# A change to a kernel

A Trainium2 kernel in raw Bass. Each change is traced through the code before it is run; then its result is given, and at the end why.

## The inputs

From the reference program:

~~~python
kernel_name = 'mk_recurrent_d1_jaxref_r8_d7aa6b'
~~~

The reference program's inputs, by name, type and shape:

~~~text
L0_attn_x: float32 [16, 512, 128]
L0_attn_conv_w: float32 [128, 1, 4]
L0_attn_conv_b: float32 [128]
L0_attn_W_r: float32 [128, 128]
L0_attn_b_r: float32 [128]
L0_attn_W_i: float32 [128, 128]
L0_attn_b_i: float32 [128]
L0_attn_log_a: float32 [128]
L0_attn_W_out: float32 [128, 128]
L0_attn_gamma: float32 [128]
L0_ffn_wqkv: float32 [2, 128, 1536]
L0_ffn_q_scale: float32 [2, 64]
L0_ffn_k_scale: float32 [2, 64]
L0_ffn_wo: float32 [2, 512, 128]
L0_ffn_ln_g: float32 [2, 128]
L0_ffn_ln_b: float32 [2, 128]
L0_ffn_w1: float32 [2, 128, 682]
L0_ffn_b1: float32 [2, 682]
L0_ffn_w2: float32 [2, 341, 128]
L0_ffn_b2: float32 [2, 128]
~~~

## The kernel

This version passes the check below. Parts that the changes do not touch are left out, as marked.

~~~python
from contextlib import ExitStack
import numpy as np
import concourse.bass as bass
from concourse import mybir
F32 = mybir.dt.float32
BF16 = mybir.dt.bfloat16
F32R = mybir.dt.float32r
ALU = mybir.AluOpType
ACT = mybir.ActivationFunctionType
AX = mybir.AxisListType.X
NB, L, D = 16, 512, 128
TPB = L // 128
NT = NB * TPB
DEPTH, HEADS, DH, WIN = 2, 8, 64, 64
# ... lines 15 to 22 left out
def program(nc, d, out):
    ctx = ExitStack()
    with ctx:
# ... lines 26 to 37 left out
        tabl = sb("tabl", [128, 2, TPB, 2, DH])
        cols = sb("cols", [128, 32])
        gam = sb("gam", [128, 128])
        idf = sb("idf", [128, 128])
# ... lines 42 to 50 left out
        ro = sb("ro", [128, NB, TPB])
# ... lines 52 to 63 left out
        ps = ctx.enter_context(nc.psum_tensor("ps", [128, 8, 512], F32))
# ... lines 65 to 79 left out
        one, eps_ln, eps_rms, ln2x8, mln2 = (cst[:, i:i + 1] for i in range(5))
# ... lines 81 to 97 left out
        def seq(buf, b):
            return buf[:, b * L:(b + 1) * L]
        def tiles(buf):
            return buf.rearrange("p (t d) -> p t d", t=TPB)
        def heads(buf):
            return buf.rearrange("p (h e) -> p h e", e=DH)
# ... lines 104 to 109 stand in the diff
            sem(n_) for n_ in ("s_idf", "s_tab", "s_qks", "s_mask", "s_wts", "s_w1", "s_w2", "s_gam", "s_wq1", "s_hsh", "s_h2", "s_xa"))
        s_wq0 = [sem(f"s_wq0{c}") for c in range(3)]
        s_vlo = [sem(f"s_vlo{t}") for t in range(TPB)]
        s_vhi = [sem(f"s_vhi{t}") for t in range(TPB)]
        s_out = [sem("s_out0"), sem("s_out1")]
        s_qkv, s_vm, s_sim, s_tpq, s_tpk, s_tpp, s_av = (
            sem(n_) for n_ in ("s_qkv", "s_vm", "s_sim", "s_tpq", "s_tpk", "s_tpp", "s_av"))
        s_wo, s_mu, s_va, s_tx, s_mmo, s_ug, s_ua, s_y, s_gr, s_gi, s_te, s_b1 = (
            sem(n_) for n_ in ("s_wo", "s_mu", "s_va", "s_tx", "s_mmo", "s_ug", "s_ua", "s_y", "s_gr", "s_gi", "s_te", "s_b1"))
        s_sq, s_rr0, s_rr, s_PT, s_v, s_qk, s_o, s_e = (
            sem(n_) for n_ in ("s_sq", "s_rr0", "s_rr", "s_PT", "s_v", "s_qk", "s_o", "s_e"))
        s_x, s_sqh, s_rv, s_rs, s_ln0, s_ln, s_ez, s_lnu, s_whi, s_hnhi, s_gl, s_r, s_ti = (
            sem(n_) for n_ in ("s_x", "s_sqh", "s_rv", "s_rs", "s_ln0", "s_ln", "s_ez", "s_lnu", "s_whi",
                               "s_hnhi", "s_gl", "s_r", "s_ti"))
        s_dec, s_rt0, s_rt, s_osq, s_rms0, s_rms, s_s, s_th = (
            sem(n_) for n_ in ("s_dec", "s_rt0", "s_rt", "s_osq", "s_rms0", "s_rms", "s_s", "s_th"))
        s_cst, s_tabm, s_nmr, s_t2, s_ss0, s_ss, s_nm, s_rd, s_kt, s_wlo = (
            sem(n_) for n_ in ("s_cst", "s_tabm", "s_nmr", "s_t2", "s_ss0", "s_ss", "s_nm", "s_rd", "s_kt", "s_wlo"))
        s_bn, s_st, s_dcy, s_dk, s_xadd, s_hc, s_hn, s_b1g, s_gh, s_oa = (
            sem(n_) for n_ in ("s_bn", "s_st", "s_dcy", "s_dk", "s_xadd", "s_hc", "s_hn", "s_b1g", "s_gh", "s_oa"))
        s_hxf, s_xf, s_cv, s_xi, s_a2n, s_hs, s_osum, s_eg, s_em, s_eo = (
            sem(n_) for n_ in ("s_hxf", "s_xf", "s_cv", "s_xi", "s_a2n", "s_hs", "s_osum", "s_eg", "s_em", "s_eo"))
        s_zero, s_nrm, s_add, s_tn, s_pn, s_hi, s_h, s_hnlo, s_a2, s_in = (
            sem(n_) for n_ in ("s_zero", "s_nrm", "s_add", "s_tn", "s_pn", "s_hi", "s_h", "s_hnlo", "s_a2", "s_in"))
        def tensor(e):
            def mm(o, lhsT, rhs, start=True, stop=True):
                return e.matmul(o, lhsT, rhs, start=start, stop=stop, skip_group_check=True)
            def ln_turn(b, bank):
                e.wait_ge(s_nrm, b + 1)
                for t in range(TPB):
                    k = e.transpose(ps[:, bank, t * 128:(t + 1) * 128], xnb[:, t * 128:(t + 1) * 128], idf[:])
                k.then_inc(s_tx, 1)
# ... lines 142 to 144 left out
                return k
            def qk_proj(l, i):
                b, t = divmod(i, TPB)
                n = l * NT + i
                if i == 0:
                    e.wait_ge(s_wlo, 4 * l + 2)
# ... lines 151 to 157 stand in the diff
                n = l * NT + i
                b, t = divmod(i, TPB)
                if i == 0:
                    e.wait_ge(s_wlo, 4 * l + 3)
                if i >= 4:
                    e.wait_ge(s_o, n - 3)
                elif i:
# ... lines 165 to 178 stand in the diff
                e.wait_ge(s_kt, min(n + 2, l * NT + NT))
                for g in range(8):
                    if g % 4 == 0:
                        e.wait_ge(s_pn, 2 * n + g // 4 + 1)
                    k = e.transpose(ps[:, 5 + g // 4, (g % 4) * 128:(g % 4 + 1) * 128], P[:, g, :], idf[:])
                k.then_inc(s_tpp, 1)
            def turn_qk(l, i):
                n = l * NT + i
                c0 = tq[i % 2]
                e.wait_ge(s_tn, n + 1)
# ... lines 189 to 199 stand in the diff
                e.wait_ge(s_kt, n + 1)
                if n == 0:
                    e.wait_ge(s_mask, 48)
                if n:
                    e.wait_ge(s_e, 2 * n)
                for hh, (p, _) in enumerate(HALF):
# ... lines 206 to 216 left out
            def attend(l, i):
                n = l * NT + i
                b, t = divmod(i, TPB)
                m = l * NB + b
                e.wait_ge(s_PT, n + 1)
                e.wait_ge(s_vhi[t], 16 * (m + 1))
                if t:
                    e.wait_ge(s_vlo[t], 16 * (m + 1))
                else:
                    e.wait_ge(s_zero, l + 1)
                if i + 3 < NT:
                    e.wait_ge(s_v, n + 4)
                else:
                    e.wait_ge(s_o, n)
                for c in range(4):
                    for w in range(2):
                        for hh in range(2):
                            V = Vn if w else Vs
                            h = 2 * c + hh
                            k = mm(ps[64 * hh:64 * hh + 64, 7, c * 128 + w * 64:c * 128 + w * 64 + 64],
                                   V[:, t, h * DH:(h + 1) * DH], PT[:, 4 * hh + c, 64 * w:64 * w + 64])
                k.then_inc(s_av, 1)
            def proj(l, b, u, bank):
                for c in range(4):
                    k = mm(ps[:, bank, 0:256], wo[:, l, c, :], oT[:, c, u * 256:u * 256 + 256], c == 0, c == 3)
                k.then_inc(s_wo, 1)
            def mean(l, b, bank):
                e.wait_ge(s_h2, 32 * (l * NB + b + 1))
                mm(ps[:, bank, :], avg[:], h2[:]).then_inc(s_mu, 1)
            def var(l, b, bank):
                e.wait_ge(s_sqh, l * NB + b + 1)
# ... lines 248 to 254 stand in the diff
                k.then_inc(s_b1, 1)
            def rec_out(b, bank):
                e.wait_ge(s_hs, b + 1)
                a = seq(A, b)
                for t in range(TPB):
                    k = mm(ps[:, bank, t * 128:(t + 1) * 128], a[:, t * 128:(t + 1) * 128], wr[:, 2, :])
                k.then_inc(s_mmo, 1)
            def up(l, b):
# ... lines 263 to 270 left out
                for j, (o, n) in enumerate(CH):
                    if b:
                        e.wait_ge(s_gl, 3 * (m - 1) + j + 1)
                    elif j < 2:
                        e.wait_ge(s_e, 2 * (l + 1) * NT - 1 + j)
                    else:
                        e.wait_ge(s_PT, (l + 1) * NT)
                    three(3 + j, HID + o, n).then_inc(s_ug, 1)
# ... lines 279 to 289 stand in the diff
                if b == 0:
                    e.wait_ge(s_w2, 16 * (l + 1))
                if b:
                    e.wait_ge(s_xf, m)
                for j, (o, n) in enumerate(CH):
                    e.wait_ge(s_hxf, 3 * m + j + 1)
                    k = mm(ps[:, 6, :], w2[0:n, j, :], hxf[0:n, b % 2, j, :], j == 0, j == 2)
                k.then_inc(s_y, 1)
# ... lines 298 to 304 stand in the diff
                    e.wait_ge(s_rv, NB)
                else:
                    e.wait_ge(s_ti, b)
                mm(ps[:, 7, :], wr[:, 0, :], cv[b % 2]).then_inc(s_gr, 1)
            def gates2(b):
                e.wait_ge(s_r, b + 1)
                mm(ps[:, 7, :], wr[:, 1, :], cv[b % 2]).then_inc(s_gi, 1)
            def end_turn(b):
                e.wait_ge(s_xf, NB + b + 1)
                if b == 0:
                    e.wait_ge(s_rv, 2 * NB)
# ... lines 316 to 318 left out
                for t in range(TPB):
                    k = e.transpose(ps[:, 7, t * 128:(t + 1) * 128], x[:, t * 128:(t + 1) * 128], idf[:])
                k.then_inc(s_te, 1)
            e.wait_ge(s_idf, 16)
            ln_turn(0, 2)
            qk_proj(0, 0)
            for l in range(DEPTH):
                if l:
                    e.wait_ge(s_ti, NB)
                for i in range(NT + 4):
                    if 0 < i < NT:
                        qk_proj(l, i)
                    if l and i == 2:
# ... lines 332 to 375 stand in the diff
                    if i == NT + 3:
                        bias1(l)
                for b in range(NB + 3):
                    if b < NB:
                        up(l, b)
                    if l == 0 and b == NB:
                        e.wait_ge(s_hxf, 3 * NB)
                        qk_proj(1, 0)
                    if 0 <= b - 1 < NB:
                        if l == 0 and b != 3:
                            gates(b - 1)
                        down(l, b - 1)
                        if l == 0 and b == 3:
# ... lines 389 to 397 stand in the diff
                        mean(l, NB - 1, 7)
                    if b == 2:
                        if l == 0:
                            e.wait_ge(s_ti, 2)
                        var(l, NB - 1, 7)
                    if l and 0 <= b - 2 < NB:
                        end_turn(b - 2)
        def scalar(e):
            act = e.activation
            def ln_root(b):
                e.wait_ge(s_st, b + 1)
                act(rst[:], mv[:, :, 1], ACT.Ln, bias=eps_ln).then_inc(s_ln0, 1)
                e.wait_ge(s_ln0, b + 1)
                act(rst[:], rst[:], ACT.Exp, scale=-0.5).then_inc(s_ln, 1)
            def ln_keep(b, bank):
                e.wait_ge(s_tx, b + 1)
                act(seq(X, b), ps[:, bank, :], ACT.Copy).then_inc(s_x, 1)
            def rec_decay(b):
                act(seq(B, b), seq(B, b), ACT.Exp, scale=half, bias=half).then_inc(s_dec, 1)
            def rec_root2(b):
                w = wk[b % 2]
                e.wait_ge(s_a2n, b + 1)
                act(w, w, ACT.Ln, bias=one).then_inc(s_rt0, 1)
                e.wait_ge(s_rt0, b + 1)
                act(w, w, ACT.Exp, scale=0.5, bias=mln2).then_inc(s_rt, 1)
            def rec_square(b, bank):
                e.wait_ge(s_oa, b + 1)
# ... lines 425 to 437 stand in the diff
                    k = act(a, a, ACT.Copy, scale=ro[:, b, t:t + 1])
                k.then_inc(s_s, 1)
            def log_var(l, b, bank):
                m = l * NB + b
                e.wait_ge(s_va, m + 1)
                act(rsd[:], ps[:, bank, :], ACT.Ln, bias=eps_ln).then_inc(s_rv, 1)
            def root_var(l, b):
                m = l * NB + b
                e.wait_ge(s_rv, m + 1)
                act(rsd[:], rsd[:], ACT.Exp, scale=-0.5).then_inc(s_rs, 1)
            def square_hc(l, b):
                m = l * NB + b
                e.wait_ge(s_hc, m + 1)
                if m:
                    e.wait_ge(s_hn, m)
                act(rsd[:], sq[:], ACT.Square).then_inc(s_sqh, 1)
            def square(l, i):
# ... lines 455 to 458 left out
                act(heads(sqk[:]), ps[:, 0:2, :].rearrange("p i (h e) -> p (i h) e", e=DH), ACT.Square).then_inc(s_sq, 1)
            def norm_rt(l, i):
# ... lines 461 to 464 left out
                act(rr[:], ss[:], ACT.Ln, scale=65536.0).then_inc(s_rr0, 1)
                e.wait_ge(s_rr0, n + 1)
                act(rr[:], rr[:], ACT.Exp, scale=-0.5, bias=ln2x8).then_inc(s_rr, 1)
# ... lines 468 to 473 left out
            def exps(l, i, s):
# ... lines 475 to 480 left out
                for g in range(4 * s, 4 * s + 4):
                    k = act(P[:, g, :], ps[:, 3 + s, (g % 4) * 128:(g % 4 + 1) * 128], ACT.Exp,
                            bias=nm[:, g:g + 1], accum_out=den[:, g:g + 1])
# ... lines 484 to 495 left out
            def keep_q(l, i):
                n = l * NT + i
                e.wait_ge(s_tpq, n + 1)
# ... lines 499 to 501 left out
            def keep_o(l, i):
                n = l * NT + i
                b, t = divmod(i, TPB)
                m = l * NB + b
                e.wait_ge(s_av, n + 1)
                if b:
                    e.wait_ge(s_wo, 2 * (m - 1) + t // 2 + 1)
                act(oT[:, :, t * 128:(t + 1) * 128], ps[:, 7, :].rearrange("p (c q) -> p c q", c=4),
                    ACT.Copy).then_inc(s_o, 1)
# ... lines 511 to 516 left out
            def gelu(l, b, j):
# ... lines 518 to 523 left out
                act(gl[j][0:n, :], ps[0:n, 3 + j, :], ACT.Gelu, bias=b1g[0:n, 1, j:j + 1]).then_inc(s_gl, 1)
            def gates(b):
                e.wait_ge(s_gr, b + 1)
                e.wait_ge(s_hnlo, b + 1)
                act(seq(B, b), ps[:, 7, :], ACT.Tanh, scale=0.5, bias=hbr).then_inc(s_r, 1)
            def gates2(b):
# ... lines 530 to 532 left out
                act(ti[b % 2], ps[:, 7, :], ACT.Tanh, scale=0.5, bias=hbi).then_inc(s_ti, 1)
            def end_turn(b):
# ... lines 535 to 537 left out
                act(ge[b % 2], ps[:, 7, :], ACT.Tanh, scale=0.5).then_inc(s_th, 1)
# ... lines 539 to 547 left out
            e.wait_ge(s_wq0[2], 16)
            act(wqkv[:, 0, 1024:1536], wraw[:, 1024:1536], ACT.Copy).then_inc(s_whi, 1)
            for l in range(DEPTH):
                if l:
                    e.preload_act_table_set(ATTN)
# ... lines 553 to 591 stand in the diff
                        e.wait_ge(s_dcy, 1)
                        act(ez, ax, ACT.Exp, scale=-1.0).then_inc(s_ez, 1)
                    if l == 0 and i == 1:
                        e.wait_ge(s_dcy, 2)
                        act(lnu, u, ACT.Ln).then_inc(s_lnu, 1)
                    if i == NT + 2:
                        e.wait_ge(s_tpk, (l + 1) * NT)
# ... lines 599 to 606 stand in the diff
                    if b < NB:
                        for j in range(3):
                            gelu(l, b, j)
                    if l == 0 and 3 <= b < 6:
                        c = b - 3
# ... lines 612 to 624 left out
                    if l and b < NB:
                        rec_scale(b)
                    if b == 1:
                        square_hc(l, NB - 1)
                    if b == 2:
# ... lines 630 to 636 stand in the diff
            def ts(o, a, s1, s2, op0, op1):
                return e.tensor_scalar(o, a, s1, s2, op0, op1)
            def ts1(o, a, s1, op0):
                return e.tensor_scalar(o, a, s1, None, op0)
            def set_decay(part):
                if part == 0:
                    e.wait_ge(s_mask, 48)
                    ts1(nx, LA, -1.0, ALU.mult).then_inc(s_dk, 1)
# ... lines 645 to 647 left out
                if part == 1:
# ... lines 649 to 655 left out
                if part == 2:
                    e.wait_ge(s_lnu, 1)
                    e.wait_ge(s_dk, 3)
                    e.scalar_tensor_tensor(dd, dd, ru, lnu, ALU.mult, ALU.add).then_inc(s_dk, 1)
# ... lines 660 to 662 left out
                    ts1(half, dd, -4.0, ALU.mult)
                    ts1(hbr, BR, 0.5, ALU.mult)
                    ts1(hbi, BI, 0.5, ALU.mult)
# ... lines 666 to 677 left out
            def ln_shift(b):
                e.wait_ge(s_ln, b + 1)
                e.scalar_tensor_tensor(nmr[:], mv[:, :, 0], -1.0, rst[:], ALU.mult, ALU.mult).then_inc(s_nmr, 1)
# ... lines 681 to 684 left out
            def set_tables(l, qs):
# ... lines 686 to 688 left out
                for i in range(2):
                    for s in range(2):
                        k = e.tensor_tensor(tabl[:, i, :, s, :], tabl[:, i, :, s, :],
                                            qv[:, i, s, :].unsqueeze(1).to_broadcast([128, TPB, DH]), ALU.mult)
                k.then_inc(s_tabm, 1)
            def rotate(l, i, part):
                n, t = l * NT + i, i % TPB
# ... lines 696 to 716 stand in the diff
                e.tensor_reduce(sums[:, :, 0], heads(sqk[:]), AX, ALU.add).then_inc(s_ss0, 1)
                e.wait_ge(s_ss0, n + 1)
                if n:
                    e.wait_ge(s_rr0, n)
                e.tensor_reduce(ss[:], sums[:], AX, ALU.max).then_inc(s_ss, 1)
            def row_max(l, i, s):
                n = l * NT + i
                S4 = ps[:, 3 + s, :].rearrange("p (g k) -> p g k", g=4)
                e.wait_ge(s_sim, 2 * n + s + 1)
                if n:
                    e.wait_ge(s_e, 2 * n - 1 + s)
                e.tensor_reduce(nm[:, 4 * s:4 * s + 4], S4, AX, ALU.max, negate=True).then_inc(s_nm, 1)
# ... lines 729 to 746 left out
            def proj_add(l, b, u, bank):
                m = l * NB + b
                x = X[:, b * L + u * 256:b * L + u * 256 + 256]
                e.wait_ge(s_wo, 2 * m + u + 1)
                if l == 0:
                    e.wait_ge(s_xa, 16 * (b + 1))
                e.tensor_tensor(x, ps[:, bank, 0:256], x, ALU.add).then_inc(s_xadd, 1)
            def centre(l, b, bank):
                m = l * NB + b
                e.wait_ge(s_mu, m + 1)
                if m:
                    e.wait_ge(s_hn, m)
                e.tensor_tensor(sq[:], h2[:], ps[:, bank, :], ALU.subtract).then_inc(s_hc, 1)
            def scale_hc(l, b):
                m, hn = l * NB + b, seq(B, b)
                e.wait_ge(s_rs, m + 1)
                if l:
                    e.wait_ge(s_hs, b + 1)
                e.tensor_tensor(hn, sq[:], rsd[:], ALU.mult).then_inc(s_hn, 1)
# ... lines 766 to 773 left out
            def rec_root(b):
                w = wk[b % 2]
                e.wait_ge(s_a2, b + 1)
                ts(w, w, 1.0, -1.0, ALU.min, ALU.mult).then_inc(s_a2n, 1)
            def rec_scan(b):
                a, r = seq(A, b), seq(B, b)
                e.wait_ge(s_in, b + 1)
                e.tensor_tensor_scan(a, r, a, 0.0, ALU.mult, ALU.add).then_inc(s_hs, 1)
            def rec_sum(b):
                e.wait_ge(s_osq, b + 1)
                e.tensor_reduce(ro[:, b, :], tiles(xnb), AX, ALU.add).then_inc(s_osum, 1)
            def rec_gamma(b, bank):
# ... lines 786 to 788 left out
                e.tensor_tensor(tiles(seq(A, b)), tiles(ps[:, bank, :]), gam[:].unsqueeze(1).to_broadcast([128, TPB, 128]),
                                ALU.mult).then_inc(s_oa, 1)
            def hidden(l, b, j):
# ... lines 792 to 798 left out
                e.scalar_tensor_tensor(hxf[0:n, b % 2, j, :], ps[0:n, j, :], b1g[0:n, 0, j:j + 1], gl[j][0:n, :],
                                       ALU.add, ALU.mult).then_inc(s_hxf, 1)
# ... lines 801 to 804 left out
            def conv(b):
# ... lines 806 to 808 left out
                ts(y, x, cw[3], CB, ALU.mult, ALU.add).then_inc(s_cv, 1)
                for q, j in enumerate((2, 1, 0)):
                    e.wait_ge(s_cv, 4 * b + q + 1)
                    e.scalar_tensor_tensor(y[:, 3 - j:], x[:, :L - 3 + j], cw[j], y[:, 3 - j:], ALU.mult, ALU.add).then_inc(s_cv, 1)
            def gates2(b):
                e.wait_ge(s_ti, b + 1)
                e.scalar_tensor_tensor(seq(A, b), ti[b % 2], 1.0, cv[b % 2], ALU.add, ALU.mult).then_inc(s_xi, 1)
            def end_out(b):
                g = ge[b % 2]
                e.wait_ge(s_th, b + 1)
                e.scalar_tensor_tensor(g, g, 1.0, ps[:, 7, :], ALU.add, ALU.mult).then_inc(s_eg, 1)
                e.wait_ge(s_eg, b + 1)
                e.wait_ge(s_s, b + 1)
                e.tensor_tensor(g, g, seq(A, b), ALU.mult).then_inc(s_em, 1)
# ... lines 823 to 828 left out
            e.memset(h2[64:128, 0:1], 0.0)
            e.memset(hsh[64:128, :, 0:1], 0.0).then_inc(s_cst, 1)
            ln_stats(0)
            ln_shift(0)
            for c in range(2):
# ... lines 834 to 881 stand in the diff
                        e.wait_ge(s_whi, 4 * l + 4)
                        e.scalar_tensor_tensor(w1r[:, 1, :], w1[:], lcol(l, 0), w1r[:, 0, :].bitcast(F32),
                                               ALU.mult, ALU.subtract).then_inc(s_wlo, 1)
# ... lines 885 to 890 stand in the diff
                    if b < NB:
                        for j in range(3):
                            hidden(l, b, j)
                        if l == 0 and b:
                            conv(b)
# ... lines 896 to 899 left out
                    if 0 <= b - 1 < NB:
                        if l == 0 and b == NB:
                            e.wait_ge(s_ua, 3 * NB)
                            for p in range(3):
                                rotate(1, 0, p)
                        down_add(l, b - 1)
# ... lines 906 to 912 stand in the diff
                            conv(0)
                    if b == 1:
                        centre(l, NB - 1, 7)
                    if b == 2:
                        scale_hc(l, NB - 1)
                    if l and 0 <= b - 2 < NB:
                        end_out(b - 2)
        def gpsimd(e):
            def tt(o, a, b_, op):
                return e.tensor_tensor(o, a, b_, op)
# ... lines 923 to 929 stand in the diff
                v = heads(tq[i % 2])
                e.wait_ge(s_add, n + 1)
                e.wait_ge(s_rr, n + 1)
                tt(v, v, rr[:].unsqueeze(2).to_broadcast([128, 16, DH]), ALU.mult).then_inc(s_tn, 1)
            def normalise(l, i, s):
                n = l * NT + i
                g = slice(4 * s, 4 * s + 4)
                e.wait_ge(s_rd, 2 * n + s + 1)
                tt(P[:, g, :], P[:, g, :], rden[:, g].unsqueeze(2).to_broadcast([128, 4, 128]), ALU.mult).then_inc(s_pn, 1)
            def ln_apply(b):
                xb = tiles(xr[b % 2])
                e.wait_ge(s_nmr, b + 1)
                if b:
                    e.wait_ge(s_tx, b)
                for t in range(TPB):
# ... lines 945 to 956 stand in the diff
                w, r = wk[b % 2], seq(B, b)
# ... lines 958 to 965 stand in the diff
                e.wait_ge(s_rt, b + 1)
                tt(a, a, wk[b % 2], ALU.mult).then_inc(s_in, 1)
            def split_hn(l, b):
                m = l * NB + b
# ... lines 970 to 998 stand in the diff
                for b in range(NB + 3):
# ... lines 1000 to 1006 stand in the diff
            def load_tables(l, qs):
                qv = qs.rearrange("p (i s e) -> p i s e", i=2, s=2)
                e.dma_start(tabl[:], d["tab"]).then_inc(s_tab, 16)
                for i, n in enumerate(("q_scale", "k_scale")):
                    e.dma_start(qv[:, i, 0, :], d[n][l].partition_broadcast(128)).then_inc(s_qks, 16)
# ... lines 1012 to 1020 left out
            def shift_h(l, b):
                m = l * NB + b
                if l == 0:
                    e.wait_ge(s_x, b + 1)
# ... lines 1025 to 1035 left out
            def shift_h2(l, b):
                m = l * NB + b
                e.wait_ge(s_xadd, 2 * m + 2)
# ... lines 1039 to 1054 left out
            e.dma_start(idf[:], d["idf"]).then_inc(s_idf, 16)
# ... lines 1056 to 1066 left out
            load_w2(0)
            e.dma_start(gam[:], d["gamma"].partition_broadcast(128)).then_inc(s_gam, 16)
            for b in range(2):
                e.wait_ge(s_nrm, b + 1)
                load_x(b + 2, xr[b], b)
            for l in range(DEPTH):
# ... lines 1073 to 1081 stand in the diff
                        load_x(b + 2, xr[b % 2], b % 2)
                shift_h2(l, NB - 1)
                if l == 0:
                    e.wait_ge(s_wo, 2 * NB)
                    for c in range(3):
                        if c:
# ... lines 1088 to 1123 left out
def constants():
# ... lines 1125 to 1132 left out
    scale = np.power(base[None, :].astype(np.float64), power[:, None].astype(np.float64))
    scale = np.concatenate([scale, scale], -1)
    cos, sin = np.cos(fr), np.sin(fr)
    sgn = np.concatenate([-np.ones(32), np.ones(32)])[None, :]
    tab = np.stack([np.stack([8 * cos * scale, 8 * sin * scale * sgn], 1),
                    np.stack([cos / scale, sin / scale * sgn], 1)], 0)
# ... lines 1139 to 1142 left out
    first = ok & (k >= 64)
    mask = np.where(np.stack([first, ok], 1), f(0.0), f(-1e30))
# ... lines 1145 to 1147 left out
def kernel(**inputs):
# ... lines 1149 to 1164 left out
    feed = {
        "x": a["x"], "cols": cols, "idf": eye, "idb": eye.astype(ml_dtypes.bfloat16),
        "mask": mask.astype(ml_dtypes.bfloat16), "avg": np.full((128, 128), 1.0 / D, np.float32), "tab": tab,
# ... lines 1168 to 1175 left out
    out = nc.dram_tensor("out_0", (NB, L, D), F32, kind="ExternalOutput").ap()
# ... lines 1177 to 1179 left out
~~~

## The check

Each version is built for the chip and then run in the instruction-level simulator with its race detector on. The run must end, and the outputs must be finite and agree with the reference within bounds. A version can fail by a data race, a semaphore race, a deadlock, NaN or inf, wrong values, a read of memory that it has not written, or a refusal by the build. The simulator fills memory that was never written with NaN and refuses most reads of bytes that still belong to an earlier tile.

## Change 1, to the kernel above

~~~diff
--- before.py
+++ after.py
@@ -104,6 +104,9 @@
         def hit(i, first):
             b, r = divmod(i - first, 4)
             return b if r == 0 and 0 <= b < NB else None
+        def due(i, first):
+            b = hit(i, first)
+            return ([0] if i == 0 and first < 0 else []) + ([] if b is None else [b])
         HALF = (slice(0, 64), 0), (slice(64, 128), 1)
         s_xin = [sem("s_xin0"), sem("s_xin1")]
         s_idf, s_tab, s_qks, s_mask, s_wts, s_w1, s_w2, s_gam, s_wq1, s_hsh, s_h2, s_xa = (
@@ -151,7 +154,7 @@
                 if t == 0:
                     e.wait_ge(s_h, l * NB + b + 1)
                 if n:
-                    e.wait_ge(s_t2, 2 * n)
+                    e.wait_ge(s_t2, n)
                 product(ps[:, 0, :], b, t, 0)
                 product(ps[:, 1, :], b, t, 1).then_inc(s_qkv, 1)
             def v_proj(l, i):
@@ -165,14 +168,16 @@
                     e.wait_ge(s_v, n)
                 product(ps[:, 7, :], b, t, 2).then_inc(s_vm, 1)
             def side_free(l, i):
-                if (b := hit(i, 6)) is not None:
+                if (b := hit(i, 5)) is not None:
                     e.wait_ge(s_xadd, 2 * (l * NB + b) + 1)
+                elif (b := hit(i, 7)) is not None:
+                    e.wait_ge(s_xadd, 2 * (l * NB + b) + 2)
                 elif (b := hit(i, 8)) is not None:
-                    e.wait_ge(s_xadd, 2 * (l * NB + b) + 2)
-                elif (b := hit(i, 9)) is not None:
                     e.wait_ge(s_hc, l * NB + b + 1)
-                elif (b := hit(i, 11)) is not None:
+                elif (b := hit(i, 10)) is not None:
                     e.wait_ge(s_rv, l * NB + b + 1)
+                elif l and (b := hit(i, 6)) is not None:
+                    e.wait_ge(s_osq, b + 1)
             def turn_p(l, i):
                 n = l * NT + i
                 e.wait_ge(s_qk, min(n + 2, l * NT + NT))
@@ -189,11 +194,11 @@
                 if n > 1:
                     e.wait_ge(s_PT, n - 1)
                 for c in range(4):
+                    k = e.transpose(ps[:, 5, c * 128:(c + 1) * 128], c0[:, c * 128:(c + 1) * 128], idf[:])
+                k.then_inc(s_tpq, 1)
+                for c in range(4):
                     k = e.transpose(ps[:, 6, c * 128:(c + 1) * 128], c0[:, (4 + c) * 128:(5 + c) * 128], idf[:])
                 k.then_inc(s_tpk, 1)
-                for c in range(4):
-                    k = e.transpose(ps[:, 5, c * 128:(c + 1) * 128], c0[:, c * 128:(c + 1) * 128], idf[:])
-                k.then_inc(s_tpq, 1)
             def sims(l, i):
                 n, t = l * NT + i, i % TPB
                 e.wait_ge(s_qk, n + 1)
@@ -248,7 +253,7 @@
                 mm(ps[:, bank, :], avg[:], rsd[:]).then_inc(s_va, 1)
             def bias1(l):
                 e.wait_ge(s_w1, 16 * (l + 1))
-                e.wait_ge(s_t2, 2 * (l + 1) * NT)
+                e.wait_ge(s_t2, (l + 1) * NT)
                 for h in range(2):
                     for j, (o, n) in enumerate(CH):
                         k = mm(ps[0:n, 1, 3 * h + j:3 * h + j + 1], w1[:, h * HID + o:h * HID + o + n], lcol(l, 1))
@@ -279,11 +284,11 @@
                     if b:
                         e.wait_ge(s_hxf, 3 * (m - 1) + j + 1)
                     elif j == 0:
-                        e.wait_ge(s_t2, 2 * (l + 1) * NT)
+                        e.wait_ge(s_t2, (l + 1) * NT)
                     elif j == 1:
                         e.wait_ge(s_b1g, l + 1)
                     else:
-                        e.wait_ge(s_rv, l * NB + NB - 1)
+                        e.wait_ge(s_xadd, 2 * (l + 1) * NB)
                     three(j, o, n).then_inc(s_ua, 1)
             def down(l, b):
                 m = l * NB + b
@@ -298,7 +303,7 @@
             def gates(b):
                 e.wait_ge(s_cv, 4 * (b + 1))
                 if b == 0:
-                    e.wait_ge(s_xadd, 2 * NB)
+                    e.wait_ge(s_o, NT)
                 elif b == 1:
                     e.wait_ge(s_hc, NB)
                 elif b == 2:
@@ -332,44 +337,43 @@
                         e.wait_ge(s_xf, NB)
                         e.wait_ge(s_gl, 3 * NB)
                         e.wait_ge(s_hxf, 3 * NB)
-                    if 0 <= i - 2 < NT:
-                        turn_qk(l, i - 2)
-                    if 0 <= i - 4 < NT:
-                        attend(l, i - 4)
                     extra = False
-                    if l == 0:
-                        if (b := hit(i, -3)) is not None and b:
-                            e.wait_ge(s_x, b)
-                            side_free(l, i - 1)
-                            ln_turn(b, 2)
-                            extra = True
-                    elif (b := hit(i, 7)) is not None:
+                    if l and (b := hit(i, 6)) is not None:
                         side_free(l, i - 1)
                         rec_out(b, 2)
                         extra = True
                     if 0 <= i - 2 < NT:
+                        turn_qk(l, i - 2)
+                    if l == 0 and (b := hit(i, -4)) is not None:
+                        e.wait_ge(s_x, b)
+                        side_free(l, i - 1)
+                        ln_turn(b, 2)
+                        extra = True
+                    if 0 <= i - 4 < NT:
+                        attend(l, i - 4)
+                    if 0 <= i - 2 < NT:
                         sims(l, i - 2)
                     if 0 <= i - 3 < NT:
                         turn_p(l, i - 3)
-                    if i >= 6:
+                    if i >= 5:
                         if not extra:
                             side_free(l, i - 1)
                         elif l == 0:
-                            e.wait_ge(s_x, hit(i, -3) + 1)
-                        else:
-                            e.wait_ge(s_osq, hit(i, 7) + 1)
-                    if (b := hit(i, 6)) is not None:
+                            e.wait_ge(s_x, hit(i, -4) + 1)
+                        elif hit(i, 10) is not None:
+                            e.wait_ge(s_osq, hit(i, 6) + 1)
+                    if (b := hit(i, 5)) is not None:
                         e.wait_ge(s_o, l * NT + 4 * b + 2)
                         if l == 0 and b == 0:
                             e.wait_ge(s_wts, 48)
                             e.wait_ge(s_x, 3)
                         proj(l, b, 0, 2)
-                    if (b := hit(i, 8)) is not None:
+                    if (b := hit(i, 7)) is not None:
                         e.wait_ge(s_o, l * NT + 4 * b + 4)
                         proj(l, b, 1, 2)
-                    if (b := hit(i, 9)) is not None:
+                    if (b := hit(i, 8)) is not None:
                         mean(l, b, 2)
-                    if (b := hit(i, 11)) is not None:
+                    if (b := hit(i, 10)) is not None:
                         var(l, b, 2)
                     if i < NT:
                         v_proj(l, i)
@@ -389,9 +393,6 @@
                             gates(b - 1)
                         if l == 0:
                             gates2(b - 1)
-                    if b == 0:
-                        e.wait_ge(s_o, l * NT + NT)
-                        proj(l, NB - 1, 1, 7)
                     if b == 1:
                         if l == 0:
                             e.wait_ge(s_ti, 1)
@@ -425,13 +426,14 @@
                 if b:
                     e.wait_ge(s_osum, b)
                 act(xnb, ps[:, bank, :], ACT.Square).then_inc(s_osq, 1)
-            def rec_rms(b):
-                e.wait_ge(s_osum, b + 1)
-                act(ro[:, b, :], ro[:, b, :], ACT.Ln, scale=1.0 / D, bias=eps_rms).then_inc(s_rms0, 1)
-                e.wait_ge(s_rms0, b + 1)
-                act(ro[:, b, :], ro[:, b, :], ACT.Exp, scale=-0.5).then_inc(s_rms, 1)
+            def rec_rms(part):
+                s = ro[:, 0:NB - 1, :] if part == 0 else ro[:, NB - 1, :]
+                e.wait_ge(s_osum, NB - 1 + part)
+                act(s, s, ACT.Ln, scale=1.0 / D, bias=eps_rms).then_inc(s_rms0, 1)
+                e.wait_ge(s_rms0, part + 1)
+                act(s, s, ACT.Exp, scale=-0.5).then_inc(s_rms, 1)
             def rec_scale(b):
-                e.wait_ge(s_rms, b + 1)
+                e.wait_ge(s_rms, 1 if b < NB - 1 else 2)
                 e.wait_ge(s_oa, b + 1)
                 for t in range(TPB):
                     a = A[:, b * L + t * 128:b * L + (t + 1) * 128]
@@ -553,39 +555,40 @@
                 for i in range(NT + 4):
                     if 0 <= i - 1 < NT:
                         keep_v(l, i - 1)
-                    if l and (b := 0 if i == 0 else hit(i, -1)) is not None:
-                        rec_decay(b)
                     if 0 <= i - 3 < NT:
                         exps(l, i - 3, 1)
                     if 0 <= i - 2 < NT:
                         keep_q(l, i - 2)
                     if 0 < i < NT:
                         square(l, i)
-                    if (b := hit(i, 12)) is not None:
+                    if (b := hit(i, 11)) is not None:
                         log_var(l, b, 2)
+                    if 0 <= i - 4 < NT:
+                        keep_o(l, i - 4)
                     if 0 <= i - 1 < NT:
                         norm_rt(l, i - 1)
-                    if (b := hit(i, 12)) is not None:
-                        root_var(l, b)
                     if l == 0:
-                        if (b := hit(i, -3)) is not None and b:
+                        if (b := hit(i, 11)) is not None:
+                            root_var(l, b)
+                        if (b := hit(i, -4)) is not None:
                             ln_keep(b, 2)
-                    elif (b := hit(i, 7)) is not None:
-                        rec_square(b, 2)
-                    if 0 <= i - 4 < NT:
-                        keep_o(l, i - 4)
-                    if l == 0:
-                        if (b := hit(i, -5)) is not None and b > 1:
+                        if (b := hit(i, 10)) is not None:
+                            square_hc(l, b)
+                        if (b := hit(i, -6)) is not None and b > 1:
                             ln_root(b)
                     else:
-                        if (b := hit(i, 2)) is not None:
+                        for b in due(i, -4):
+                            rec_decay(b)
+                        if (b := hit(i, 12)) is not None:
+                            root_var(l, b)
+                        if (b := hit(i, 1)) is not None:
                             rec_root2(b)
-                        if (b := hit(i, 11)) is not None:
-                            rec_rms(b)
+                        if (b := hit(i, 9)) is not None:
+                            square_hc(l, b)
+                        if (b := hit(i, 6)) is not None:
+                            rec_square(b, 2)
                     if 0 <= i - 3 < NT:
                         keep_p(l, i - 3)
-                    if (b := hit(i, 10)) is not None:
-                        square_hc(l, b)
                     if 0 <= i - 2 < NT:
                         exps(l, i - 2, 0)
                     if l == 0 and i == 0:
@@ -599,8 +602,9 @@
                         split_hn(l, 0)
                         e.wait_ge(s_w1, 16 * (l + 1))
                         act(w1r[:, 0, :], w1[:], ACT.Copy, scale=lcol(l, 0)).then_inc(s_whi, 1)
-                log_var(l, NB - 2, 2)
-                root_var(l, NB - 2)
+                if l:
+                    root_var(l, NB - 2)
+                    rec_rms(0)
                 for b in range(NB + 3):
                     if b + 1 < NB:
                         split_hn(l, b + 1)
@@ -630,7 +634,7 @@
                         log_var(l, NB - 1, 7)
                         root_var(l, NB - 1)
                         if l:
-                            rec_rms(NB - 1)
+                            rec_rms(1)
                     if l and 0 <= b - 2 < NB:
                         end_turn(b - 2)
         def vector(e):
@@ -696,21 +700,22 @@
                 qk = ps[:, 0:2, :].rearrange("p i (h e) -> p i h e", e=DH)
                 o1 = tq[i % 2].rearrange("p (i h e) -> p i h e", i=2, e=DH)
                 o2 = t2.rearrange("p (i h e) -> p i h e", i=2, e=DH)
-                if part == 0:
+                if part == 2:
                     C = tabl[:, :, t, 0, :].unsqueeze(2).to_broadcast([128, 2, HEADS, DH])
-                    e.wait_ge(s_sq, n + 1)
                     if n > 1:
                         e.wait_ge(s_tpk, n - 1)
+                    e.tensor_tensor(o1, qk, C, ALU.mult).then_inc(s_t2, 1)
+                    return
+                S, s = tabl[:, :, t, 1, :], part
+                if s == 0:
+                    e.wait_ge(s_sq, n + 1)
+                    if n:
+                        e.wait_ge(s_add, n)
                     if i == 0:
                         e.wait_ge(s_tabm, l + 1)
-                    e.tensor_tensor(o1, qk, C, ALU.mult)
-                    return
-                S, s = tabl[:, :, t, 1, :], part - 1
-                if n and s == 0:
-                    e.wait_ge(s_add, n)
                 e.tensor_tensor(o2[:, :, :, 32 * s:32 * s + 32], qk[:, :, :, 32 - 32 * s:64 - 32 * s],
                                 S[:, :, 32 * s:32 * s + 32].unsqueeze(2).to_broadcast([128, 2, HEADS, 32]),
-                                ALU.mult).then_inc(s_t2, 1)
+                                ALU.mult)
             def norm_sum(l, i):
                 n = l * NT + i
                 e.wait_ge(s_sq, n + 1)
@@ -834,48 +839,59 @@
                 split_wqkv(0, c, wraw[:, c * 512:(c + 1) * 512])
             set_tables(0, qs0)
             ln_stats(1)
+            ln_shift(1)
             for p in range(3):
                 rotate(0, 0, p)
             split_wqkv(0, 2, wraw[:, 1024:1536])
             for l in range(DEPTH):
                 for i in range(NT + 4):
-                    if 0 <= i - 1 < NT:
-                        norm_sum(l, i - 1)
-                    if l == 0 and (b := hit(i, -4)) is not None and b:
-                        ln_shift(b)
                     if 0 <= i - 3 < NT:
                         invert(l, i - 3, 0)
-                    if (b := hit(i, 9)) is not None:
+                    if (b := hit(i, 8)) is not None:
                         proj_add(l, b, 1, 2)
-                    if (b := hit(i, 7)) is not None:
-                        proj_add(l, b, 0, 2)
-                    if l and (b := hit(i, 3)) is not None:
-                        rec_scan(b)
-                    if (b := hit(i, 10)) is not None:
-                        centre(l, b, 2)
+                    if l == 0:
+                        if (b := hit(i, 6)) is not None:
+                            proj_add(l, b, 0, 2)
+                        if (b := hit(i, 9)) is not None:
+                            centre(l, b, 2)
+                    else:
+                        if (b := hit(i, 13)) is not None:
+                            scale_hc(l, b)
+                        for b in due(i, -2):
+                            rec_root(b)
                     if 0 <= i - 2 < NT:
                         keep_k(l, i - 2)
                     if 0 <= i - 3 < NT:
                         invert(l, i - 3, 1)
-                    if (b := hit(i, 13)) is not None:
-                        scale_hc(l, b)
                     if l == 0:
-                        if (b := hit(i, -6)) is not None and b > 1:
+                        if (b := hit(i, 12)) is not None:
+                            scale_hc(l, b)
+                        if (b := hit(i, -5)) is not None and b > 1:
+                            ln_shift(b)
+                        if (b := hit(i, -7)) is not None and b > 1:
                             ln_stats(b)
                     else:
-                        if (b := hit(i, 0)) is not None:
-                            rec_root(b)
-                        if (b := hit(i, 10)) is not None:
+                        if (b := hit(i, 8)) is not None:
                             rec_sum(b)
-                        if (b := hit(i, 7)) is not None:
+                        if (b := hit(i, 9)) is not None:
+                            centre(l, b, 2)
+                        if (b := hit(i, 6)) is not None:
                             rec_gamma(b, 2)
+                        if (b := hit(i, 3)) is not None:
+                            rec_scan(b)
                     if 0 < i < NT:
                         rotate(l, i, 0)
-                    for s in range(2):
-                        if 0 <= i - 2 < NT:
-                            row_max(l, i - 2, s)
-                        if 0 < i < NT:
-                            rotate(l, i, 1 + s)
+                        rotate(l, i, 1)
+                    if 0 <= i - 2 < NT:
+                        row_max(l, i - 2, 0)
+                    if 0 < i < NT:
+                        rotate(l, i, 2)
+                    if 0 <= i - 2 < NT:
+                        row_max(l, i - 2, 1)
+                    if l and (b := hit(i, 5)) is not None:
+                        proj_add(l, b, 0, 2)
+                    if i < NT:
+                        norm_sum(l, i)
                     if l == 0 and i < 3:
                         set_decay(i)
                     if i == NT + 2:
@@ -885,6 +901,7 @@
                 if l == 0:
                     e.wait_ge(s_gam, 16)
                     ts1(gam[:], gam[:], 0.5, ALU.mult).then_inc(s_gh, 1)
+                proj_add(l, NB - 1, 1, 2)
                 bias1(l)
                 scale_hc(l, NB - 2)
                 for b in range(NB + 3):
@@ -906,7 +923,6 @@
                         if l == 0:
                             gates2(b - 1)
                     if b == 0:
-                        proj_add(l, NB - 1, 1, 7)
                         if l:
                             rec_sum(NB - 1)
                         else:
@@ -923,7 +939,7 @@
             def add_qk(l, i):
                 n = l * NT + i
                 r1 = tq[i % 2]
-                e.wait_ge(s_t2, 2 * n + 2)
+                e.wait_ge(s_t2, n + 1)
                 tt(r1[:], r1[:], t2[:], ALU.add).then_inc(s_add, 1)
             def scale_qk(l, i):
                 n = l * NT + i
@@ -945,12 +961,14 @@
                     k = e.tensor_scalar(xnb[:, t * 128:(t + 1) * 128], xb[:, t, :], rst[:, t:t + 1], nmr[:, t:t + 1],
                                         ALU.mult, ALU.add)
                 k.then_inc(s_nrm, 1)
-            def shift_split(l, b):
+            def shift_hi(l, b):
                 m = l * NB + b
                 e.wait_ge(s_hsh, 32 * (m + 1))
                 if m > 1:
                     e.wait_ge(s_vm, 4 * m - 4)
                 e.tensor_scalar(hT[:, b % 2, 0, :], hsh[:, b % 2, :], 1.0, 0.0, ALU.mult, ALU.add).then_inc(s_hi, 1)
+            def shift_lo(l, b):
+                m = l * NB + b
                 e.wait_ge(s_hi, m + 1)
                 tt(hT[:, b % 2, 1, :], hsh[:, b % 2, :], hT[:, b % 2, 0, :].bitcast(F32), ALU.subtract).then_inc(s_h, 1)
             def rec_a2(b):
@@ -958,8 +976,8 @@
                 e.wait_ge(s_dec, b + 1)
                 if b == 0:
                     e.wait_ge(s_hxf, 3 * NB)
-                else:
-                    e.wait_ge(s_in, max(b - 1, 1))
+                elif b > 1:
+                    e.wait_ge(s_in, b - 1)
                 tt(w, r, r, ALU.mult).then_inc(s_a2, 1)
             def rec_input(b):
                 a = seq(A, b)
@@ -970,29 +988,39 @@
                 e.wait_ge(s_hnhi, m + 1)
                 tt(hnr[:, b % 2, 1, :], seq(B, b), hnr[:, b % 2, 0, :].bitcast(F32), ALU.subtract).then_inc(s_hnlo, 1)
             ln_apply(0)
+            ln_apply(1)
             for l in range(DEPTH):
                 if l:
                     e.wait_ge(s_y, NB)
                 e.memset(kT[:, :, 0:64], 0.0)
                 e.memset(Vs[0:64, 0, :], 0.0).then_inc(s_zero, 1)
                 if l == 0:
-                    shift_split(0, 0)
+                    shift_hi(0, 0)
+                    shift_lo(0, 0)
                 for i in range(NT + 4):
-                    if 0 <= i - 1 < NT:
-                        add_qk(l, i - 1)
-                    for s in range(2):
-                        if 0 <= i - 3 < NT:
-                            normalise(l, i - 3, s)
-                    if l == 0 and (b := hit(i, -4)) is not None and b:
-                        ln_apply(b)
-                    if l and (b := 0 if i == 0 else hit(i, -1)) is not None:
-                        rec_a2(b)
-                    if (b := hit(i, -2)) is not None and b:
-                        shift_split(l, b)
+                    if 0 <= i - 3 < NT:
+                        normalise(l, i - 3, 0)
+                    if l and (b := hit(i, 2)) is not None:
+                        rec_input(b)
+                    if 0 <= i - 3 < NT:
+                        normalise(l, i - 3, 1)
+                    if l == 0:
+                        if (b := hit(i, -5)) is not None and b > 1:
+                            ln_apply(b)
+                        if (b := hit(i, -3)) is not None:
+                            shift_hi(l, b)
+                            shift_lo(l, b)
+                    else:
+                        if (b := hit(i, -4)) is not None:
+                            shift_hi(l, b)
+                        for b in due(i, -3):
+                            rec_a2(b)
+                        if (b := hit(i, -1)) is not None:
+                            shift_lo(l, b)
                     if 0 <= i - 1 < NT:
                         scale_qk(l, i - 1)
-                    if l and (b := hit(i, 2)) is not None:
-                        rec_input(b)
+                    if i < NT:
+                        add_qk(l, i)
                     if i == NT + 2:
                         e.wait_ge(s_hnhi, l * NB + 1)
                         split_hn(l, 0)
@@ -1000,7 +1028,8 @@
                     if b + 1 < NB:
                         split_hn(l, b + 1)
                     if l == 0 and b == 9:
-                        shift_split(1, 0)
+                        shift_hi(1, 0)
+                        shift_lo(1, 0)
         def sync(e):
             def load_x(b, buf, k):
                 e.dma_start(tiles(buf), xd[b]).then_inc(s_xin[k], 16)
@@ -1073,9 +1102,9 @@
                 for i in range(NT + 4):
                     if 0 <= i - 1 < NT:
                         shift_v(l, i - 1)
-                    if (b := hit(i, 9)) is not None:
+                    if (b := hit(i, 8)) is not None:
                         shift_h2(l, b)
-                    if (b := hit(i, -3)) is not None and b > l:
+                    if (b := hit(i, -6 if l else -4)) is not None and b > l:
                         shift_h(l, b)
                     if l == 0 and (b := hit(i, -4)) is not None and 1 < b < NB - 2:
                         e.wait_ge(s_nrm, b + 1)
~~~

### Trace

1. Hunks in order.
 - `due` is added: hit, plus `[0]` at i=0.
 - `qk_proj`, `bias1` and `up` count s_t2 once per tile. `up` j=2 (bank 2) waits on s_xadd instead of s_rv.
 - `side_free`: offsets 5, 7, 8, 10, plus offset 6 with s_osq in layer 1.
 - `turn_qk`: q (bank 5) is transposed before k (bank 6).
 - `gates(0)` waits s_o instead of s_xadd.
 - PE loop: order and offsets change; the last proj moves from bank 7 after the loop to bank 2 at i=67.
 - `rec_rms`: two batches over ro. ACT, DVE and Pool loops get new offsets.
 - `rotate`: parts 0 and 1 write t2, part 2 writes tq and alone increments s_t2. `norm_sum` and `add_qk` run at i.
 - `ln_shift(1)` and `ln_apply(1)` move to preludes. `shift_split` is cut in two. Sync offsets change.

2. s_t2. Parts 0 and 1 carry no increment; part 2 of tile n brings it to n+1. VectorE is strict FIFO by the Trainium skill (TensorE), so part 2's completion covers the two t2 writes. Readers: `add_qk` waits n+1, `qk_proj` waits n (n=1: 1; n=64: 64), `bias1` waits 64 and 128. t2 reuse: part 0 waits `s_add >= n`. tq reuse: part 2 waits `s_tpk >= n-1`, and with k transposed last, that now covers q's reads as well, since matmuls complete in order by the Trainium skill (TensorE). `s_tabm` sits in part 0, ahead of part 2's table read.

3. norm_sum(n) at DVE i: ss reuse waits `s_rr0 >= n`, from norm_rt(i-1) at ACT i, which needs norm_sum(i-1) from DVE i-1. No cycle. At n=64 the wait is 64, made at l=0, i=64. The guard on sqk inside `square` is left out.

4. Bank 2, layer 0. PE writers by i: ln_turn(b) at 4b-4, proj0 at 5+4b, proj1 at 7+4b, mean at 8+4b, var at 10+4b. At i=4 ln_turn(2) has no closing s_x wait because i<5; proj(0,0) at i=5 has `s_x 3`, which covers it. At i=8: side_free(7) waits s_xadd 2, made by proj_add(0,1) at DVE i=8 early; ln_turn(3); wait s_x 4; mean(0). At i=9 s_hc 1, from centre at DVE 9, precedes proj0(1). At i=10 s_xadd 3 precedes var(0); at i=11 s_rv 1 precedes proj1(1).

5. Bank 2, layer 1. i=6: side_free(5) waits for proj0's add, then rec_out(0). Is the missing wait at i=6 a hole? `hit(6,10)` is None, nothing else writes bank 2 there, and at i=7 side_free(6) falls to `s_osq >= 1`. s_osq implies s_oa, because rec_square waits s_oa, so both readers are covered. i=10: rec_out(1), wait s_osq 2, var(0). i=66: rec_out(15), s_osq 16, var(14).

6. Ends of loops. log_var(14) falls at i=67, so its removed extra call is matched. Root_var(14): l=0 at 67; l=1 at 68, hence `if l: root_var(l, NB-2)`. scale_hc(14) falls at 68 or 69, once explicitly. proj_add(15,0): 66 or 65 in the loop; proj_add(15,1) at 68, explicit with bank 2. `up` j=2 waits s_xadd 32 or 64, and earlier bank 2 readers were waited for before proj1(15). Counts agree.

7. Bank 7: `gates(0)` needs keep_o(63), s_o 64. In layer 1 mean(15) waits s_h2, which follows s_xadd, s_wo and proj1's own s_o wait. Ordered.

8. sq and rsd, layer 1: root_var(b) at 12+4b, scale_hc(b) at 13+4b early, centre(b+1) at 13+4b later, square_hc(b+1) at ACT 13+4b with `s_hn`. log_var(b+1) follows at 15+4b. Layer 0: 11, 12, 13, 14. Both hold.

9. Recurrent chain: decay 4b-4, a2 4b-3, root 4b-2, root2 4b+1, input 4b+2, scan 4b+3, out 4b+6. At i=0 `due(0,-4)` gives [0,1], `due(0,-3)` [0], `due(0,-2)` [0]; each batch appears once. wk reuse: rec_a2(b) waits `s_in >= b-1`, met by rec_input(b-2) at 4b-6. rec_a2(1) loses its s_in 1 wait; its slot wk[1] is not used by batch 0, and what wk overlays is left out. The s_hxf 48 wait of b=0 stands ahead of it on Pool.

10. rec_rms: part 0 waits s_osum 15 (rec_sum(14) at DVE i=64); part 1 waits 16 (post-loop b=0). s_rms0 is 1, then 2; rec_scale waits 1 for b<15, else 2, and part 1 runs at b=2. No stranded wait.

11. shift_hi(1,b) at 4b-4 waits s_vm 4m-4, ending with v_proj at 4b-5; shift_lo at 4b-1; qk_proj at 4b waits s_h. At i=0 shift_hi(1,1) waits s_vm 64. Sync's shift_h(1,b) at 4b-6 needs the hsh slot freed at 4b-9. Its waits are left out.

12. Prelude. Pool now runs `ln_apply(1)` before shift_hi(0,0), so qk_proj(0,0) depends on s_nmr 2, thus on ln_shift(1) and ACT's ln_root(1). ln_apply(1) also needs s_tx 1, from ln_turn(0), which is ahead of qk_proj(0,0). Does ACT run ln_root(1) before square(0,0)? If it ran after, the wait would be circular. The ACT prelude lines are left out. DVE's ln_shift(1) itself precedes rotate(0,0), so no printed line closes a cycle.

13. Later LN: ln_stats(2) at i=1, root 2, shift 3, apply 3, turn 4, keep 4. ln_apply(2) waits s_tx 2 from i=0. The chain advances.

14. Within an iteration: PE turn_p(i-3) needs normalise at Pool i, which needs invert(i-3,1) after keep_k(i-2), which needs turn_qk(i-2), already ahead on PE. rec_square at ACT i needs rec_gamma at DVE i, after keep_k; PE waits on it only after sims and turn_p. No cycle.

15. Weighing: no printed line yields a fault. The riskiest new access is rec_out(0) in bank 2 without an in-iteration wait, closed by `elif l and (b := hit(i, 6))` with s_osq. What remains is the unseen ACT prelude order (hang) and the wk overlay (race). The forecast is a pass.

Verdict before the run: it passes the check (chance of passing: 73 in 100).

### Result

The version passed the check.

## Why change 1 passed

A near version deadlocked:

~~~text
DeadlockException: Deadlock detected!
simulate(): machine quiescent with 7 timeline(s) still parked — deadlock:
  Core 0: DVE waits for PL, PL waits for DVE.
  Core 0: DVE is stuck at I-19956 (TensorScalarPtr, kernel.py:642): s_a2 (Sem213) is 2 and must be >= 3. PL I-23034 (TensorTensor, kernel.py:938) would add 1, but comes 2 instructions after I-23031, where PL is stuck; 13 more instructions would add to it.
  Core 0: PL is stuck at I-23031 (TensorTensor, kernel.py:938): s_rd (Sem182) is 133 and must be >= 134. DVE I-19962 (Reciprocal, kernel.py:739) would add 1, but comes 4 instructions after I-19956, where DVE is stuck; 122 more instructions would add to it.
[cut]
~~~

From that version to this one:

~~~diff
--- before.py
+++ after.py
@@ -858,5 +858,5 @@
                         if (b := hit(i, 13)) is not None:
                             scale_hc(l, b)
-                        for b in due(i, -3):
+                        for b in due(i, -2):
                             rec_root(b)
                     if 0 <= i - 2 < NT:
~~~

The tightest place is `rec_root` on the vector queue in layer 1. It waits `e.wait_ge(s_a2, b + 1)`, and it stands between `invert(l, i - 3, 0)` and `invert(l, i - 3, 1)`. On Pool, `rec_a2(b)` runs at i=4b-3, behind both `normalise` calls. The second one waits for s_rd from the later `invert`.

With `due(i, -3)`, `rec_root(2)` ran in trip i=5 and needed s_a2 3. The only source was `rec_a2(2)` in the same Pool trip, behind `normalise(l, 2, 1)`. With n=66, that call needs s_rd 2*66+1+1 = 134. `invert` part 0 had brought s_rd to 133, and part 1 stood behind `rec_root(2)`. The message shows exactly these values: s_a2 2 of 3, s_rd 133 of 134.

`for b in due(i, -2):` puts `rec_root(2)` at i=6, one trip after its producer, so DVE can finish `invert` part 1 of trip 5 first. At i=0 and i=1 no `normalise` runs, so batches 0 and 1 did not hang in the near version. The deciding rule comes from the code and the message: two in-order queues must not each stand at a wait that only an instruction behind the other queue's wait can meet.

On a chip. No chip run of this version is shown, and a pass in the simulator leaves that open.

The trace in hindsight. The forecast was right. Step 9 lists a2 at 4b-3 and root at 4b-2, the one-trip gap that decides the case, but it does not say why the gap is needed. Step 14 follows `normalise` to `invert(i-3,1)` and `keep_k`, yet never places `rec_root` ahead of that `invert`, so the riskiest cycle was not tested. Step 12 rested on the left-out ACT prelude, step 9 on the left-out overlay of `wk`, and step 11 on the left-out waits of `shift_h`. The pass settles these for the simulator: no hang from the prelude, and no race reported on `wk` or `hsh`.

To carry over. When software-pipelined stages are shifted between two in-order queues, check for each consumer placed early in a trip whether its producer, in the same trip on the other queue, stands behind a wait that only a later instruction of the consumer's queue can meet.
